# A change to a kernel

A Trainium2 kernel in raw Bass. Each change is traced through the code before it is run; then its result is given, and at the end why.

## The inputs

From the reference program:

~~~python
kernel_name = 'mk_sandwich_d2_jaxref_r8_501cb5'
~~~

The reference program's inputs, by name, type and shape:

~~~text
L0_attn_inputs: float32 [8, 1024, 128]
L0_attn_W_Q: float32 [128, 1024]
L0_attn_W_K: float32 [128, 1024]
L0_attn_W_V: float32 [128, 1024]
L0_attn_W_fc: float32 [1024, 128]
L0_attn_gamma: float32 [128]
L0_attn_beta: float32 [128]
L0_ffn_w1_w: float32 [512, 128]
L0_ffn_w1_s: float32 [512]
L0_ffn_w2_w: float32 [512, 128]
L0_ffn_w2_s: float32 [512]
L0_ffn_h1_w: float32 [512, 512]
L0_ffn_h1_s: float32 [512]
L0_ffn_h2_w: float32 [512, 512]
L0_ffn_h2_s: float32 [512]
L0_ffn_w3_w: float32 [128, 512]
L0_ffn_w3_s: float32 [128]
L1_attn_Wqkv: float32 [384, 128]
L1_attn_bqkv: float32 [384]
L1_attn_Wgate: float32 [128, 128]
L1_attn_bgate: float32 [128]
L1_attn_Wout: float32 [128, 128]
L1_attn_bout: float32 [128]
L1_attn_pos_bias: float32 [68, 16]
L1_attn_offsets: int32 [68]
L1_ffn_w1_w: float32 [512, 128]
L1_ffn_w1_s: float32 [512]
L1_ffn_w2_w: float32 [512, 128]
L1_ffn_w2_s: float32 [512]
L1_ffn_h1_w: float32 [512, 512]
L1_ffn_h1_s: float32 [512]
L1_ffn_h2_w: float32 [512, 512]
L1_ffn_h2_s: float32 [512]
L1_ffn_w3_w: float32 [128, 512]
L1_ffn_w3_s: float32 [128]
~~~

## The kernel

This version passes the check below. Parts that the changes do not touch are left out, as marked.

~~~python
import numpy as np
from contextlib import ExitStack
import concourse.bass as bass
from concourse import mybir
F32 = mybir.dt.float32
F32R = mybir.dt.float32r
I32 = mybir.dt.int32
ALU = mybir.AluOpType
ACT = mybir.ActivationFunctionType
AX = mybir.AxisListType
P = 128
B, N, D = 8, 1024, 128
NT = N // P
CH = 512
NC = N // CH
H0, DK = 16, 64
NF = H0 * DK // P
HID = 512
NB = HID // P
H1, HD = 16, 8
NG, GH = 4, 4
NOFF = 68
REACH = 192
WIN = P + REACH
# ... lines 25 to 28 left out
def f32(ap):
    return ap.bitcast(F32)
class Norm:
# ... lines 32 to 41 left out
    def statistics(self, src, tiles=range(NT)):
        for t in tiles:
            self.nc.vector.bn_stats(self.stats[:, t, :], src[:, t, 0:D]).then_inc(self.stats_done, 1)
# ... lines 45 to 48 left out
    def root(self, pool, minus_half):
        pool.wait_ge(self.moments_done, NT)
        self.nc.gpsimd.tensor_scalar(self.var_eps[:, :], self.mean_var[:, :, 1], EPS, None,
                                     ALU.add).then_inc(self.eps_added, 1)
# ... lines 53 to 55 left out
    def apply(self, dve, out, src, done, tiles=range(NT)):
        dve.wait_ge(self.moments_done, NT)
        dve.wait_ge(self.rstd_ready, 1)
        for t in tiles:
            self.nc.vector.tensor_scalar(out[:, t, 0:D], src[:, t, 0:D], self.mean_var[:, t, 0:1],
                                         self.rstd[:, t:t + 1], ALU.subtract, ALU.mult).then_inc(done, 1)
def turns(nc, sems, turn, head, tail):
# ... lines 63 to 76 left out
def split(nc, eng, hi, lo, x, done, base):
    nc.vector.tensor_copy(hi, x).then_inc(done, 1)
    eng.wait_ge(done, base + 1)
    nc.vector.tensor_tensor(lo, x, f32(hi), ALU.subtract).then_inc(done, 1)
# ... lines 81 to 86 left out
def linear_attention(nc, x_in, x_out, W_Q, W_K, W_VT, W_fc, gamma, beta, c_ident, c_headcol, c_headsel):
    with ExitStack() as ctx:
        def sb(name, shape, dt=F32):
            return ctx.enter_context(nc.sbuf_tensor("la_" + name, shape, dt))
        sems = []
        def sem(name):
            s = ctx.enter_context(nc.semaphore("la_" + name))
            sems.append(s)
            return s
        ps = ctx.enter_context(nc.psum_tensor("la_ps", [P, 8, CH], F32))
        ident = sb("ident", [P, P])
# ... lines 98 to 108 left out
        xt_hi = [sb(f"xt_hi{i}", [P, N], F32R) for i in range(2)]
# ... lines 110 to 123 left out
        w_in = sem("w_in")
# ... lines 125 to 132 left out
        k_ready = sem("k_ready")
# ... lines 134 to 152 left out
        with nc.Block() as block:
            @block.sync
            def _(sp):
                sp.dma_start(q[:, 0, :], W_Q).then_inc(w_in, 16)
                sp.dma_start(q[:, 1, :], W_K).then_inc(w_in, 16)
                sp.dma_start(wvt[:, :, :], W_VT.rearrange("(f p) d -> p f d", p=P)).then_inc(w_in, 16)
                sp.dma_start(wfc[:, :, :], W_fc.rearrange("(f p) d -> p f d", p=P)).then_inc(w_in, 16)
                sp.dma_start(ident[:, :], c_ident).then_inc(w_in, 16)
                sp.dma_start(headcol[:, :, :], c_headcol.rearrange("p (f c) -> p f c", f=NF)).then_inc(w_in, 16)
                sp.dma_start(q[:, 2, :], c_headsel).then_inc(w_in, 16)
                sp.dma_start(gamma_b[:, :], gamma.rearrange("(a d) -> a d", a=1).broadcast_to([P, D])).then_inc(w_in, 16)
                sp.dma_start(beta_b[:, :], beta.rearrange("(a d) -> a d", a=1).broadcast_to([P, D])).then_inc(w_in, 16)
# ... lines 165 to 170 left out
            def _(dve):
                nc.vector.memset(rden_hi[:, :, :, :].bitcast(F32), 0.0)
                nc.vector.memset(rden_lo[:, :, :, :].bitcast(F32), 0.0)
                dve.wait_ge(w_in, 9 * 16)
# ... lines 175 to 181 left out
            def _(pe):
                pe.wait_ge(w_in, 9 * 16)
# ... lines 184 to 195 left out
        def head_pe(pe, s, bank):
            for t in range(NT):
                pe.wait_ge(xn_ready, t + 1)
                pe.transpose(ps[:, bank + t // 4, (t % 4) * P:(t % 4 + 1) * P], xn[s][:, t, 0:D],
                             ident[:, :]).then_inc(xt_mm, 1)
        def head_act(act, s, bank):
            for c in range(NC):
                act.wait_ge(xt_mm, 4 * (c + 1))
                nc.scalar.copy(xt_hi[s][:, c * CH:(c + 1) * CH], ps[:, bank + c, :]).then_inc(xt_hi_ready, 1)
        def head_lower(dve, s, bank):
            for c in range(NC):
                dve.wait_ge(xt_hi_ready, c + 1)
                nc.vector.tensor_tensor(xt_lo[s][:, c * CH:(c + 1) * CH], ps[:, bank + c, :],
                                        f32(xt_hi[s][:, c * CH:(c + 1) * CH]), ALU.subtract).then_inc(xt_ready, 1)
        def tail_dve(dve, s):
# ... lines 211 to 217 left out
            nc.vector.tensor_tensor(z[s][:, :, :], z[s][:, :, :],
                                    beta_b[:, None, :].broadcast_to([P, NT, D]), ALU.add).then_inc(affine, 1)
# ... lines 220 to 224 left out
            nc.vector.tensor_tensor(z[s][:, :, :], x[s][:, :, :], z[s][:, :, :], ALU.add).then_inc(y_ready, 1)
# ... lines 226 to 231 left out
        def head():
# ... lines 233 to 263 left out
        def turn(k, s, has_head=True, has_tail=True):
            with nc.Block() as block:
# ... lines 266 to 283 left out
                def _(act):
                    for t in range(NT):
                        for c in range(2):
# ... lines 287 to 290 left out
                            nc.scalar.activation(kn[:, t % 2, c * CH:(c + 1) * CH], ps[:, n % 4, :],
                                                 ACT.Sigmoid).then_inc(k_ready, 1)
# ... lines 293 to 310 left out
                def _(dve):
# ... lines 312 to 323 left out
                    def invert(c):
                        dve.wait_ge(den_mm, c + 1)
                        nc.vector.tensor_scalar(den[c][:, :], ps[:, 4 + c, 0:P], DEN_EPS, None,
                                                ALU.add).then_inc(den_step, 1)
# ... lines 328 to 339 left out
                    for n in range(NF * NC):
                        c, f = n // NF, n % NF
                        dve.wait_ge(spread_mm, n + 1)
                        cols = slice(c * CH, (c + 1) * CH)
# ... lines 344 to 355 left out
                def _(pe):
# ... lines 357 to 360 left out
                    def k_times_x(t):
                        pe.wait_ge(k_ready, 2 * t + 2)
# ... lines 363 to 367 left out
                    for t in range(NT):
                        toks = slice(t * P, (t + 1) * P)
                        for c in range(2):
                            n = 2 * t + c
                            if n >= 4:
                                pe.wait_ge(k_ready, n - 3)
                            cols = slice(c * CH, (c + 1) * CH)
                            three(ps[:, n % 4, :], (xt_hi[s][:, toks], xt_lo[s][:, toks]),
                                  (wk_hi[:, cols], wk_lo[:, cols])).then_inc(k_mm, 1)
# ... lines 377 to 379 left out
                    def transpose_sums():
                        pe.wait_ge(kx_copied, NF // 2)
                        for f in range(NF):
                            pe.transpose(ps[:, 6 + f // 4, (f % 4) * P:(f % 4 + 1) * P], kx[:, f, 0:D],
                                         ident[:, :]).then_inc(kxt_mm, 1)
# ... lines 385 to 403 left out
                    for n in range(NF * NC):
                        c, f = n // NF, n % NF
                        blk, cols = slice(f * P, (f + 1) * P), slice(c * CH, (c + 1) * CH)
                        if n >= 4:
                            pe.wait_ge(q_ready, n - 3)
                        else:
                            pe.wait_ge(k_ready, 2 * NT - 3 + n)
                        three(ps[:, n % 4, :], (wq_hi[:, blk], wq_lo[:, blk]),
                              (xt_hi[s][:, cols], xt_lo[s][:, cols])).then_inc(q_mm, 1)
# ... lines 413 to 453 left out
        turns(nc, sems, turn, head, tail)
def feed_forward(nc, tag, x_in, x_out, w1t, w1s, w2t, w2s, h1t, h1s, h2t, h2s, w3t, w3s, c_ident):
    with ExitStack() as ctx:
        def sb(name, shape, dt=F32):
            return ctx.enter_context(nc.sbuf_tensor(tag + name, shape, dt))
        sems = []
        def sem(name):
            s = ctx.enter_context(nc.semaphore(tag + name))
            sems.append(s)
            return s
        ps = ctx.enter_context(nc.psum_tensor(tag + "ps", [P, 8, CH], F32))
        ident = sb("ident", [P, P])
# ... lines 466 to 468 left out
        raw = sb("raw", [P, 2 * HID + 2 * NB * HID + NB * D])
# ... lines 470 to 475 left out
        xt_hi = [sb(f"xt_hi{i}", [P, N], F32R) for i in range(2)]
# ... lines 477 to 484 left out
        w_in = sem("w_in")
# ... lines 486 to 507 left out
        with nc.Block() as block:
            @block.sync
            def _(sp):
                sp.dma_start(raw[:, 0:HID], w1t).then_inc(w_in, 16)
                sp.dma_start(raw[:, HID:o1], w2t).then_inc(w_in, 16)
                sp.dma_start(raw[:, o1:o2].rearrange("p (k o) -> p k o", k=NB),
                             h1t.rearrange("(k p) o -> p k o", p=P)).then_inc(w_in, 16)
                sp.dma_start(raw[:, o2:o3].rearrange("p (k o) -> p k o", k=NB),
                             h2t.rearrange("(k p) o -> p k o", p=P)).then_inc(w_in, 16)
                sp.dma_start(raw[:, o3:].rearrange("p (k o) -> p k o", k=NB),
                             w3t.rearrange("(k p) o -> p k o", p=P)).then_inc(w_in, 16)
                for s, src in ((s1, w1s), (s2, w2s), (s3, h1s), (s4, h2s)):
                    sp.dma_start(s[:, :], src).then_inc(w_in, 16)
                sp.dma_start(s5[:, :], w3s.rearrange("(a d) -> a d", a=1).broadcast_to([P, D])).then_inc(w_in, 16)
                sp.dma_start(ident[:, :], c_ident).then_inc(w_in, 16)
# ... lines 523 to 526 left out
            def _(dve):
                dve.wait_ge(w_in, 11 * 16)
# ... lines 529 to 534 left out
        SRC = ((None, 0, 2), (None, 1, 0))
        DST = ((0, 2, 1), (1, 0, 2))
# ... lines 537 to 540 left out
        def head_pe(pe, s):
            for t in range(NT):
                pe.wait_ge(xn_ready, t + 1)
                pe.transpose(ps[:, TR + t // 4, (t % 4) * P:(t % 4 + 1) * P], xn[:, t, :],
                             ident[:, :]).then_inc(xt_mm, 1)
        def head_act(act, s, c):
            act.wait_ge(xt_mm, 4 * (c + 1))
            nc.scalar.copy(xt_hi[s][:, c * CH:(c + 1) * CH], ps[:, TR + c, :]).then_inc(xt_hi_ready, 1)
        def head_lower(dve, s, c):
            dve.wait_ge(xt_hi_ready, c + 1)
            nc.vector.tensor_tensor(xt_lo[s][:, c * CH:(c + 1) * CH], ps[:, TR + c, :],
                                    f32(xt_hi[s][:, c * CH:(c + 1) * CH]), ALU.subtract).then_inc(xt_ready, 1)
        first, second = range(NT // 2), range(NT // 2, NT)
        def tail_step(dve, s, i):
# ... lines 555 to 564 left out
            elif i == 5:
                dve.wait_ge(z_normed, NT)
                nc.vector.tensor_tensor(z[s][:, :, :], x[s][:, :, :], z[s][:, :, :], ALU.add).then_inc(y_ready, 1)
# ... lines 568 to 579 left out
        def out_of(pe, c, t, done):
            src, toks = DST[c][2], slice(t * P, (t + 1) * P)
# ... lines 582 to 586 left out
            mm.then_inc(done, 1)
        def z_of(dve, s, c, done):
            dve.wait_ge(done, 4)
# ... lines 590 to 597 left out
        def head():
# ... lines 599 to 639 left out
        def turn(k, s, has_head=True, has_tail=True):
            with nc.Block() as block:
# ... lines 642 to 659 left out
                def _(act):
# ... lines 661 to 663 left out
                    for n in range(NB * NC):
# ... lines 665 to 667 left out
                        nc.scalar.activation(gate[:, n % 3, :], ps[:, n % 3, :], ACT.Silu,
                                             scale=s1[:, n % NB:n % NB + 1]).then_inc(gate_ready, 1)
# ... lines 670 to 672 left out
                    for n in range(2 * NB * NC):
                        stage, c, o = 1 + n // (NB * NC), n // NB % NC, n % NB
                        scale = (s3, s4)[stage - 1][:, o:o + 1]
                        act.wait_ge(hid_mm, n + 1)
                        nc.scalar.activation(hid_hi[DST[c][stage]][:, o, :], ps[:, bank_of(n), :], ACT.Gelu,
                                             scale=scale).then_inc(gelu_hi, 1)
# ... lines 679 to 682 left out
                        nc.scalar.activation(full[:, n % 3, :], ps[:, bank_of(n), :], ACT.Gelu,
                                             scale=scale).then_inc(gelu_full, 1)
# ... lines 685 to 723 left out
                def _(pe):
                    for n in range(NB * NC):
                        c, f = n // NB, n % NB
                        cols, blk = slice(c * CH, (c + 1) * CH), slice(f * P, (f + 1) * P)
                        if n >= 3:
                            pe.wait_ge(full_ready, n - 2)
                        pe.matmul(ps[:, n % 3, :], w1[:, blk], xt_hi[s][:, cols], start=True, stop=False)
                        pe.matmul(ps[:, n % 3, :], w1[:, blk], xt_lo[s][:, cols], start=False, stop=True)
                        pe.matmul(ps[:, 3 + n % 3, :], w2[:, blk], xt_hi[s][:, cols], start=True, stop=False)
                        pe.matmul(ps[:, 3 + n % 3, :], w2[:, blk], xt_lo[s][:, cols], start=False,
# ... lines 734 to 736 left out
                    for n in range(2 * NB * NC):
                        stage, c, o = 1 + n // (NB * NC), n // NB % NC, n % NB
                        w, src = (h1, h2)[stage - 1], SRC[c][stage]
# ... lines 740 to 751 left out
                        for k_ in range(NB):
                            pe.matmul(ps[:, bank_of(n), :], w[:, k_, o * P:(o + 1) * P], hid_hi[src][:, k_, :],
                                      start=(k_ == 0), stop=False)
                            mm = pe.matmul(ps[:, bank_of(n), :], w[:, k_, o * P:(o + 1) * P], hid_lo[src][:, k_, :],
# ... lines 756 to 759 left out
                    pe.wait_ge(gelu_lo, NB * NC + NB)
                    if has_head:
                        pe.wait_ge(xt_ready, 1)
                    for t in range(4):
# ... lines 764 to 770 stand in the diff
        sems = []
        def sem(name):
            s = ctx.enter_context(nc.semaphore("wa_" + name))
            sems.append(s)
            return s
        ps = ctx.enter_context(nc.psum_tensor("wa_ps", [P, 8, CH], F32))
        BY_VECTOR = (2, 2, 2, 4)
        vector_heads = [GH * g + i for g in range(NG) for i in range(BY_VECTOR[g])]
        tensor_heads = [h for h in range(H1) if h not in vector_heads]
        ident, ident_r = sb("ident", [P, P]), sb("ident_r", [P, P], F32R)
        wqk_hi, wqk_lo = sb("wqk_hi", [P, 2 * D], F32R), sb("wqk_lo", [P, 2 * D], F32R)
        wvg_hi, wvg_lo = sb("wvg_hi", [P, 2 * D], F32R), sb("wvg_lo", [P, 2 * D], F32R)
        wout = sb("wout", [P, D])
        bq, bk = sb("bq", [P, 1]), sb("bk", [P, 1])
        bvg_b, bout_b = sb("bvg_b", [P, 2 * D]), sb("bout_b", [P, D])
# ... lines 786 to 792 stand in the diff
        bias_kq_lo = sb("bias_kq_lo", [P, len(tensor_heads), WIN], F32R)
        x = [sb(f"x{i}", [P, NT, D]) for i in range(2)]
        gate = [sb(f"gate{i}", [P, NT, D]) for i in range(2)]
        xn = sb("xn", [P, NT, D])
        z = xn
        xt_hi, xt_lo = sb("xt_hi", [P, N], F32R), sb("xt_lo", [P, N], F32R)
        qk_hi, qk_lo = sb("qk_hi", [P, 2, N], F32R), sb("qk_lo", [P, 2, N], F32R)
        vp = sb("vp", [P, NT, H1, 32])
        qcat = sb("qcat", [P, NG, N], F32R)
        kz = sb("kz", [P, 3, GH, N], F32R)
        top = sb("top", [P, 2, NT, GH])
        negtop = sb("negtop", [P, NT, P])
        prob = sb("prob", [P, 3 * GH * WIN])
# ... lines 806 to 815 stand in the diff
        missing = x[1][:, :, :].rearrange("p t d -> p (t d)")[0:H1, 0:2 * TAB].rearrange("p (a n) -> p a n", a=2)
        bias_row = gate[0][:, :, :].rearrange("p t d -> p (t d)")[0:H1, 0:2 * TAB].rearrange("p (a n) -> p a n", a=2)
        turned = gate[1][:, 0, :]
        norm_in = Norm(nc, sb, sem, "norm_in")
        norm_out = Norm(nc, sb, sem, "norm_out")
        w_in = sem("w_in")
        w_ready = sem("w_ready")
        hit_ready = sem("hit_ready")
# ... lines 824 to 830 left out
        xn_ready = sem("xn_ready")
        xt_mm = sem("xt_mm")
        xt_hi_ready = sem("xt_hi_ready")
        xt_ready = sem("xt_ready")
# ... lines 835 to 843 stand in the diff
        gate_ready = sem("gate_ready")
        s_mm = sem("s_mm")
        top_taken = sem("top_taken")
        bias_added = sem("bias_added")
# ... lines 848 to 850 left out
        prob_ready = sem("prob_ready")
# ... lines 852 to 867 left out
        with nc.Block() as block:
            @block.sync
            def _(sp):
                sp.dma_start(raw[:, 0:3 * D], WqkvT).then_inc(w_in, 16)
                sp.dma_start(raw[:, 3 * D:], WgateT).then_inc(w_in, 16)
                sp.dma_start(wout[:, :], WoutT).then_inc(w_in, 16)
                sp.dma_start(bq[:, :], bqkv[0:D].rearrange("(p a) -> p a", a=1)).then_inc(w_in, 16)
                sp.dma_start(bk[:, :], bqkv[D:2 * D].rearrange("(p a) -> p a", a=1)).then_inc(w_in, 16)
                sp.dma_start(bvg_b[:, 0:D], bqkv[2 * D:].rearrange("(a d) -> a d", a=1).broadcast_to([P, D])).then_inc(w_in, 16)
                sp.dma_start(bvg_b[:, D:], bgate.rearrange("(a d) -> a d", a=1).broadcast_to([P, D])).then_inc(w_in, 16)
                sp.dma_start(bout_b[:, :], bout.rearrange("(a d) -> a d", a=1).broadcast_to([P, D])).then_inc(w_in, 16)
                sp.dma_start(pos[:, :], pos_bias).then_inc(w_in, 16)
# ... lines 880 to 886 stand in the diff
                sp.wait_ge(table_out, 16)
# ... lines 888 to 894 stand in the diff
            def _(pool):
                nc.gpsimd.memset(minus_half[:, :], -0.5)
                nc.gpsimd.memset(ones[:, :], 1.0).then_inc(w_ready, 1)
                nc.gpsimd.memset(vp[:, :, :, :], 0.0).then_inc(w_ready, 1)
                pool.wait_ge(w_ready, 2)
                nc.gpsimd.memset(vp[:, :, :, HD:HD + 1], 1.0)
# ... lines 901 to 915 stand in the diff
                    dve.wait_ge(table_mm, n + 1)
                    nc.vector.tensor_scalar(missing[:, n, :], ps[0:H1, 2 + n, 0:TAB], -1.0, FAR, ALU.add,
                                            ALU.mult).then_inc(table_step, 1)
# ... lines 919 to 924 stand in the diff
                    if n >= H1:
                        nc.vector.tensor_copy(bias_qk[:, h, :], rows_).then_inc(flip_copied, 2)
                    elif h in vector_heads:
                        nc.vector.tensor_copy(bias_kq[:, vector_heads.index(h), :], rows_).then_inc(flip_copied, 2)
                    else:
                        m = tensor_heads.index(h)
                        split(nc, dve, bias_kq_hi[:, m, :], bias_kq_lo[:, m, :], rows_, flip_copied, 2 * n)
# ... lines 932 to 938 stand in the diff
                    pe.matmul(ps[0:H1, 2 + n, 0:TAB], ones[:, :], hit[:, cols], start=True, stop=True).then_inc(table_mm, 1)
                pe.wait_ge(table_in, 3 * 16)
                for n in range(2 * H1):
                    h = n % H1
                    if n < H1:
                        src = bias_qk[:, h, :]
# ... lines 945 to 951 stand in the diff
        clear(nc, sems)
        QP = (0, 0, 1)
        KP = (0, 1, 0)
        TOPS, PROBS = 0, 1
        steps = []
        for r in range(NG + 1):
            for u in range(NT + 1):
                if r < NG and u < NT:
                    steps.append((TOPS, r, u))
                if r >= 1 and u >= 1:
                    steps.append((PROBS, r - 1, u - 1))
        place = {step: m for m, step in enumerate(steps)}
        def scores_done(kind, g, t, i):
            return GH * place[kind, g, t] + i + 1
        def added_before(g, t):
            return NT * sum(BY_VECTOR[:g]) + BY_VECTOR[g] * t
# ... lines 968 to 970 left out
        def queries_of(j):
            return min(WIN, N - P * j)
# ... lines 973 to 980 left out
        def head_pe(pe):
            for t in range(NT):
                pe.wait_ge(xn_ready, t + 1)
                pe.transpose(ps[:, TR + t // 4, (t % 4) * P:(t % 4 + 1) * P], xn[:, t, :],
                             ident[:, :]).then_inc(xt_mm, 1)
        def head_act(act):
            for c in range(NC):
                act.wait_ge(xt_mm, 4 * (c + 1))
                nc.scalar.copy(xt_hi[:, c * CH:(c + 1) * CH], ps[:, TR + c, :]).then_inc(xt_hi_ready, 1)
        def head_lower(dve):
            for c in range(NC):
                dve.wait_ge(xt_hi_ready, c + 1)
                nc.vector.tensor_tensor(xt_lo[:, c * CH:(c + 1) * CH], ps[:, TR + c, :],
                                        f32(xt_hi[:, c * CH:(c + 1) * CH]), ALU.subtract).then_inc(xt_ready, 1)
        def back(pe, done):
            for t in range(NT):
                pe.transpose(ps[:, TR + t // 4, (t % 4) * P:(t % 4 + 1) * P], ot[:, t * P:(t + 1) * P],
                             ident[:, :]).then_inc(done, 1)
        def divide(dve, g, before, turned_back, inverse, divided):
            for c in range(NC):
# ... lines 1001 to 1003 left out
                bank = ps[:, TR + c, :].rearrange("p (t i e) -> p t i e", t=4, i=GH)
                nc.vector.reciprocal(rden[:, :, :, :], bank[:, :, :, HD:HD + 1]).then_inc(inverse, 1)
                dve.wait_ge(inverse, NC * before + c + 1)
                nc.vector.tensor_tensor(
                    flat[:, 4 * c:4 * c + 4, 32 * g:32 * g + 32].rearrange("p t (i e) -> p t i e", i=GH),
                    bank[:, :, :, 0:HD], rden[:, :, :, :].broadcast_to([P, 4, GH, HD]),
                    ALU.mult).then_inc(divided, 1)
        def tail_gate(dve, s):
            divide(dve, NG - 1, 0, last_back_mm, last_rden_ready, last_flat_ready)
            dve.wait_ge(last_flat_ready, NC)
            nc.vector.tensor_tensor(flat[:, :, :], flat[:, :, :], gate[s][:, :, :], ALU.mult).then_inc(gated, 1)
        def tail_flat_t(pe):
            pe.wait_ge(gated, 1)
            for t in range(NT):
                pe.transpose(ps[:, TR + t // 4, (t % 4) * P:(t % 4 + 1) * P], flat[:, t, :],
                             ident[:, :]).then_inc(flat_t_mm, 1)
# ... lines 1020 to 1029 left out
        def tail_z(dve):
            for c in range(NC):
                dve.wait_ge(out_mm, 4 * (c + 1))
                nc.vector.tensor_tensor(z[:, 4 * c:4 * c + 4, :],
                                        ps[:, TR + c, :].rearrange("p (t d) -> p t d", t=4),
                                        bout_b[:, None, :].broadcast_to([P, 4, D]), ALU.add).then_inc(z_ready, 1)
# ... lines 1036 to 1039 left out
        def tail_residual(dve, s):
            norm_out.apply(dve, z, z, z_normed)
            dve.wait_ge(z_normed, NT)
            nc.vector.tensor_tensor(z[:, :, :], x[s][:, :, :], z[:, :, :], ALU.add).then_inc(y_ready, 1)
# ... lines 1044 to 1046 left out
        def head():
# ... lines 1048 to 1084 left out
                    back(pe, last_back_mm)
                    tail_flat_t(pe)
                    tail_out(pe)
        def turn(k, s, has_head=True, has_tail=True):
# ... lines 1089 to 1109 stand in the diff
                        sp.dma_start(x[1 - s][:, :, :], rows(x_in, k + 1)).then_inc(x_loaded, 16)
                    if has_tail:
                        sp.wait_ge(stored, 16)
                @block.gpsimd
                def _(pool):
                    nc.gpsimd.memset(f32(qcat[96:128, :, :]), 0.0).then_inc(rows_zero, 1)
# ... lines 1116 to 1121 left out
                def _(act):
                    for a, (scale, bias) in enumerate(((float(HD) ** -0.5, bq), (1.0, bk))):
                        for c in range(NC):
                            act.wait_ge(qk_mm, 2 * a + c + 1)
                            nc.scalar.activation(qk[:, a, c * CH:(c + 1) * CH], ps[:, 2 * a + c, :], ACT.Identity,
# ... lines 1127 to 1148 stand in the diff
                            act.wait_ge(pv_mm, NT * (g + 1))
                            if g >= 1 and c == 0:
                                act.wait_ge(back_mm, NT * g)
                            nc.scalar.copy(ot[:, c * CH:(c + 1) * CH], ps[:, 4 + c, :]).then_inc(ot_copied, 1)
                @block.vector
                def _(dve):
                    for n in range(2 * NC):
                        a, cols = n // NC, slice((n % NC) * CH, (n % NC + 1) * CH)
                        dve.wait_ge(qk_biased, n + 1)
                        split(nc, dve, qk_hi[:, a, cols], qk_lo[:, a, cols], qk[:, a, cols], qk_ready, 2 * n)
                    if has_tail:
                        tail_gate(dve, 1 - s)
                    for t in range(NT):
                        dve.wait_ge(vg_mm, t + 1)
                        bank = ps[:, 4 + t % 2, :]
                        nc.vector.tensor_tensor(vp[:, t, :, 0:HD], bank[:, 0:D].rearrange("p (h d) -> p h d", h=H1),
                                                bvg_b[:, 0:D].rearrange("p (h d) -> p h d", h=H1),
                                                ALU.add).then_inc(v_ready, 1)
                        nc.vector.tensor_tensor(gate[s][:, t, :], bank[:, D:2 * D], bvg_b[:, D:], ALU.add).then_inc(v_ready, 1)
                    if has_tail:
                        tail_z(dve)
                    def tops(g, t):
                        lo, skip = keys_of(t)
                        cols = P * (t + 1) - lo
# ... lines 1173 to 1182 stand in the diff
                        pair = negtop[:, :, 96:96 + 2 * GH].rearrange("p t (i a) -> p t i a", a=2)
                        dve.wait_ge(top_taken, NT * GH * (g + 1))
                        if g >= 1:
                            dve.wait_ge(top_mm, NT * g)
# ... lines 1187 to 1192 left out
                    def place_tops(g):
                        for c in range(NC):
                            dve.wait_ge(top_mm, NT * g + 4 * (c + 1))
                            nc.vector.tensor_copy(qcat[96:128, g, c * CH:(c + 1) * CH],
                                                  ps[96:128, TR + c, :]).then_inc(top_ready, 1)
                    def biases(g, j):
                        n, cols = g * NT + j, queries_of(j)
                        if n >= 3:
                            dve.wait_ge(pv_mm, n - 2)
                        for i in range(BY_VECTOR[g]):
                            dve.wait_ge(s_mm, scores_done(PROBS, g, j, i))
# ... lines 1204 to 1209 stand in the diff
                                minus_tops(r - 1)
                            if r < NG and u < NT:
                                tops(r, u)
                            if r >= 1 and u == 0:
# ... lines 1214 to 1229 left out
                def _(pe):
# ... lines 1231 to 1234 left out
                    for a in range(2):
                        for c in range(NC):
                            cols = slice(c * CH, (c + 1) * CH)
                            three(ps[:, 2 * a + c, :], (wqk_hi[:, a * D:(a + 1) * D], wqk_lo[:, a * D:(a + 1) * D]),
                                  (xt_hi[:, cols], xt_lo[:, cols])).then_inc(qk_mm, 1)
                    if has_tail:
                        back(pe, last_back_mm)
                    for t in range(NT):
# ... lines 1243 to 1245 left out
                        three(ps[:, 4 + t % 2, 0:2 * D], (xt_hi[:, toks], xt_lo[:, toks]),
                              (wvg_hi[:, :], wvg_lo[:, :])).then_inc(vg_mm, 1)
                        if t == 3 and has_tail:
                            tail_flat_t(pe)
                    if has_tail:
# ... lines 1251 to 1257 stand in the diff
                        if kind == TOPS:
                            pe.wait_ge(top_taken, GH * (NT * g + t) + i + 1)
# ... lines 1260 to 1269 stand in the diff
                                      kz[:, g % 3, i, lo:P * (t + 1)], start=True, stop=True).then_inc(s_mm, 1)
                    def scores_for_probs(g, j):
                        cols = queries_of(j)
                        for i in range(GH):
                            bank_free(place[PROBS, g, j], i)
                            out = ps[:, i, 0:cols]
                            by_vector = i < BY_VECTOR[g]
                            mm = pe.matmul(out, kz[:, g % 3, i, j * P:(j + 1) * P], qcat[:, g, j * P:j * P + cols],
                                           start=True, stop=by_vector)
                            if not by_vector:
                                m = tensor_heads.index(GH * g + i)
                                pe.matmul(out, ident_r[:, :], bias_kq_hi[:, m, 0:cols], start=False, stop=False)
                                mm = pe.matmul(out, ident_r[:, :], bias_kq_lo[:, m, 0:cols], start=False, stop=True)
                            mm.then_inc(s_mm, 1)
                    def weighted(g, j):
                        n = g * NT + j
                        pe.wait_ge(prob_ready, GH * (n + 1))
                        if g >= 1 and j == 0:
                            pe.wait_ge(ot_copied, NC * g)
                        first, last = P * j, min(N, P * j + WIN)
                        for c in range(NC):
                            a, z_ = max(first, c * CH), min(last, (c + 1) * CH)
                            if a >= z_:
                                continue
                            opens = j == (0 if c == 0 else (CH - WIN) // P + 1)
                            for i in range(GH):
                                mm = pe.matmul(ps[32 * i:32 * i + 32, 4 + c, a - c * CH:z_ - c * CH],
                                               vp[:, j, GH * g + i, :], prob_of[:, n % 3, i, a - first:z_ - first],
# ... lines 1298 to 1305 stand in the diff
                            if r >= 2 and u == 0:
                                weighted(r - 2, NT - 1)
                            if r >= 1 and u == 0:
                                pe.wait_ge(top_step, 2 * r)
                                if r >= 3:
                                    pe.wait_ge(flat_ready, NC * (r - 2))
                                elif r == 1 and has_tail:
                                    pe.wait_ge(z_ready, NC)
                                for t in range(NT):
                                    pe.transpose(ps[:, TR + t // 4, (t % 4) * P:(t % 4 + 1) * P], negtop[:, t, :],
# ... lines 1316 to 1325 stand in the diff
                            if r == NG and u == 7 and has_head:
                                pe.wait_ge(flat_ready, NC * (NG - 1))
                                head_pe(pe)
                    weighted(NG - 1, NT - 1)
        turns(nc, sems, turn, head, tail)
# ... lines 1331 to 1343 stand in the diff
    part, col = np.arange(P)[:, None], np.arange(P)[None, :]
    headcol = np.zeros((P, NF, 32), np.float32)
    headsel = np.zeros((P, NF, P), np.float32)
    for f in range(NF):
        headcol[:, f, :] = np.arange(32)[None, :] == 2 * f + part // DK
# ... lines 1349 to 1358 stand in the diff
    def take(name):
        return np.ascontiguousarray(inputs[name])
    def flip(name):
        return np.ascontiguousarray(np.asarray(inputs[name]).T)
    arrays = {"x": take("L0_attn_inputs"), "L0_WQ": take("L0_attn_W_Q"), "L0_WK": take("L0_attn_W_K"),
# ... lines 1364 to 1366 left out
              "bout": take("L1_attn_bout"), "pos_bias": take("L1_attn_pos_bias"), "offsets": take("L1_attn_offsets")}
    for layer in (0, 1):
        for w in ("w1", "w2", "h1", "h2", "w3"):
            arrays[f"L{layer}_{w}t"] = flip(f"L{layer}_ffn_{w}_w")
            scale = take(f"L{layer}_ffn_{w}_s")
            arrays[f"L{layer}_{w}s"] = scale if w == "w3" else np.ascontiguousarray(scale.reshape(NB, P).T)
    arrays.update(constants())
    nc = bacc.Bacc("TRN2", target_bir_lowering=False, num_devices=1)
    aps = {k: nc.dram_tensor(f"in_{k}", v.shape, mybir.dt.from_np(v.dtype), kind="ExternalInput").ap()
           for k, v in arrays.items()}
    out = nc.dram_tensor("out_x", (B, N, D), F32, kind="ExternalOutput").ap()
# ... lines 1378 to 1380 left out
~~~

## The check

Each version is built for the chip and then run in the instruction-level simulator with its race detector on. The run must end, and the outputs must be finite and agree with the reference within bounds. A version can fail by a data race, a semaphore race, a deadlock, NaN or inf, wrong values, a read of memory that it has not written, or a refusal by the build. The simulator fills memory that was never written with NaN and refuses most reads of bytes that still belong to an earlier tile. The race detector takes semaphore waits and drains, with what follows from them, as order. Queue order serves between TensorE's matmuls and transposes, except in the row-tile case below; on another engine it does not order a compute instruction's write after an earlier compute instruction's read, whatever the distance. It also counts as data races, when nothing orders them, two engines on one PSUM bank and 32-partition quadrant, reads included; two matmuls from different row tiles of one tiling mode into one bank and quadrant; and two Pool instructions in which different Q7 cores both read or both write the same 16 partitions, the cores being counted from each operand's start partition. A wait on an engine's compute instruction covers its earlier compute instructions. Most reads of SBUF or PSUM bytes last written under another tensor's name are refused, padding included.

## Change 1, to the kernel above

~~~diff
--- before.py
+++ after.py
@@ -764,7 +764,7 @@
                         out_of(pe, 0, t, out_mm)
         turns(nc, sems, turn, head, tail)
 def window_attention(nc, x_in, x_out, WqkvT, bqkv, WgateT, bgate, WoutT, bout, pos_bias, offsets,
-                     c_ident, c_dist, c_ones_rows, c_turned, table, parts):
+                     c_ident, c_dist, c_head_rows, c_turned, table):
     with ExitStack() as ctx:
         def sb(name, shape, dt=F32):
             return ctx.enter_context(nc.sbuf_tensor("wa_" + name, shape, dt))
@@ -786,7 +786,7 @@
         minus_half = sb("minus_half", [P, NT])
         pos, off_i, off_f = sb("pos", [NOFF, H1]), sb("off_i", [NOFF, 1], I32), sb("off_f", [NOFF, 1])
         ones = sb("ones", [NOFF, H1])
-        ones_rows = sb("ones_rows", [P, GH])
+        head_rows = sb("head_rows", [P, 2, GH])
         bias_qk = sb("bias_qk", [P, H1, WIN])
         bias_kq = sb("bias_kq", [P, len(vector_heads), WIN])
         bias_kq_hi = sb("bias_kq_hi", [P, len(tensor_heads), WIN], F32R)
@@ -806,10 +806,12 @@
         prob_of = prob[:, :].rearrange("p (a i n) -> p a i n", a=3, i=GH)
         qk = prob[:, 0:2 * N].rearrange("p (a n) -> p a n", a=2)
         flat_t = prob[:, 2 * N:3 * N]
-        junk = f32(qk_lo[:, :, :]).rearrange("p a n -> p (a n)")[:, 0:4 * WIN].rearrange("p (a n) -> p a n", a=4)
+        k_parts = [qk[:, 0, :]] + [f32(xt_hi[:, :])] * (NG - 1)
+        junk = f32(qk_lo[:, 0, 0:3 * WIN]).rearrange("p (a n) -> p a n", a=3)
         ot = sb("ot", [P, N])
         rden = sb("rden", [P, 4, GH, 1])
         flat = sb("flat", [P, NT, D])
+        last_rows = f32(qk_lo[:, :, :]).rearrange("p a n -> p (a n)")[:, 0:GH * WIN].rearrange("p (a n) -> p a n", a=GH)
         raw = x[0][:, :, :].rearrange("p t d -> p (t d)")[:, 0:4 * D]
         dist = xn[:, :, :].rearrange("p t d -> p (t d)")[0:NOFF, 0:2 * TAB]
         hit = ot[0:NOFF, 0:2 * TAB]
@@ -835,9 +837,10 @@
         qk_mm = sem("qk_mm")
         qk_biased = sem("qk_biased")
         qk_ready = sem("qk_ready")
-        parts_out = sem("parts_out")
-        q_in = sem("q_in")
-        k_in = [sem(f"k_in{i}") for i in range(3)]
+        q_in = [sem(f"q_in{i}") for i in range(2)]
+        q_lo_in = sem("q_lo_in")
+        k_in = sem("k_in")
+        k_ready = sem("k_ready")
         rows_zero = sem("rows_zero")
         vg_mm = sem("vg_mm")
         v_ready = sem("v_ready")
@@ -880,7 +883,7 @@
                 sp.dma_start(off_i[:, :], offsets.rearrange("(p a) -> p a", a=1)).then_inc(w_in, 16)
                 sp.dma_start(dist, c_dist).then_inc(w_in, 16)
                 sp.dma_start(ident[:, :], c_ident).then_inc(w_in, 16)
-                sp.dma_start(ones_rows[:, :], c_ones_rows).then_inc(w_in, 16)
+                sp.dma_start(head_rows[:, :, :], c_head_rows.rearrange("p (a i) -> p a i", a=2)).then_inc(w_in, 16)
                 sp.dma_start(turned, c_turned).then_inc(w_in, 16)
                 sp.wait_ge(table_step, 4)
                 sp.dma_start(table, bias_row).then_inc(table_out, 16)
@@ -888,7 +891,7 @@
                 heads = 3 * GH
                 for dst, n, h, nh in ((bias_qk[:, :, :], 0, 0, H1),
                                       (prob[:, :].rearrange("p (h n) -> p h n", h=heads), 1, 0, heads),
-                                      (junk, 1, heads, H1 - heads)):
+                                      (last_rows, 1, heads, H1 - heads)):
                     src = bass.AP(table.tensor, (2 * h + n) * TAB + 1, [[1, P], [2 * TAB, nh], [1, WIN]])
                     sp.dma_start(dst, src).then_inc(table_in, 16)
             @block.gpsimd
@@ -901,15 +904,12 @@
                 nc.gpsimd.memset(negtop[:, :, :], 0.0)
             @block.vector
             def _(dve):
-                nc.vector.memset(kz[:, :, :, :].bitcast(F32), 0.0).then_inc(hit_ready, 1)
                 dve.wait_ge(w_in, 14 * 16)
                 nc.vector.tensor_copy(off_f[:, :], off_i[:, :]).then_inc(hit_ready, 1)
-                dve.wait_ge(hit_ready, 2)
+                dve.wait_ge(hit_ready, 1)
                 nc.vector.tensor_scalar(hit, dist, off_f[:, 0:1], None, ALU.is_equal).then_inc(hit_ready, 1)
-                for i in range(GH):
-                    nc.vector.tensor_scalar(kz[:, :, i, :], f32(kz[:, :, i, :]), ones_rows[:, i:i + 1], None, ALU.add)
-                split(nc, dve, wqk_hi[:, :], wqk_lo[:, :], raw[:, 0:2 * D], hit_ready, 3)
-                split(nc, dve, wvg_hi[:, :], wvg_lo[:, :], raw[:, 2 * D:], hit_ready, 5)
+                split(nc, dve, wqk_hi[:, :], wqk_lo[:, :], raw[:, 0:2 * D], hit_ready, 2)
+                split(nc, dve, wvg_hi[:, :], wvg_lo[:, :], raw[:, 2 * D:], hit_ready, 4)
                 nc.vector.tensor_scalar(bq[:, :], bq[:, :], float(HD) ** -0.5, None, ALU.mult)
                 nc.vector.tensor_copy(ident_r[:, :], ident[:, :])
                 for n in range(2):
@@ -919,6 +919,11 @@
                     dve.wait_ge(table_step, 2 * n + 1)
                     nc.vector.tensor_tensor(bias_row[:, n, :], ps[0:H1, n, 0:TAB], missing[:, n, :],
                                             ALU.add).then_inc(table_step, 1)
+                nc.vector.memset(f32(kz[96:128, :, :, :]), 0.0).then_inc(hit_ready, 1)
+                dve.wait_ge(hit_ready, 7)
+                for i in range(GH):
+                    nc.vector.tensor_scalar(kz[96:128, :, i, :], f32(kz[96:128, :, i, :]), head_rows[96:128, 1, i:i + 1],
+                                            None, ALU.add)
                 for n in range(2 * H1):
                     dve.wait_ge(flip_mm, n + 1)
                     h, rows_ = n % H1, ps[:, 4 + n % 4, 0:WIN]
@@ -932,7 +937,7 @@
             @block.tensor
             def _(pe):
                 pe.wait_ge(w_ready, 1)
-                pe.wait_ge(hit_ready, 3)
+                pe.wait_ge(hit_ready, 2)
                 for n in range(2):
                     cols = slice(n * TAB, (n + 1) * TAB)
                     pe.matmul(ps[0:H1, n, 0:TAB], pos[:, :], hit[:, cols], start=True, stop=True)
@@ -945,7 +950,7 @@
                     elif h < 3 * GH:
                         src = prob[:, h * WIN:(h + 1) * WIN]
                     else:
-                        src = junk[:, h - 3 * GH, :]
+                        src = last_rows[:, h - 3 * GH, :]
                     if n >= 4:
                         pe.wait_ge(flip_copied, 2 * (n - 3))
                     pe.matmul(ps[:, 4 + n % 4, 0:WIN], turned, src, start=True, stop=True).then_inc(flip_mm, 1)
@@ -1089,21 +1094,23 @@
             with nc.Block() as block:
                 @block.sync
                 def _(sp):
+                    def move(dst, part_of, a, g, done, those=range(3)):
+                        for r in those:
+                            src = (qk_hi, qk_lo)[part_of[r]]
+                            sp.dma_start(dst[32 * r:32 * r + 32], f32(src[32 * g:32 * g + 32, a, :])).then_inc(done, 16)
+                    sp.wait_ge(qk_ready, 4)
+                    move(f32(qcat[:, 0, :]), QP, 0, 0, q_in[0])
                     sp.wait_ge(qk_ready, 8)
-                    sp.dma_start(parts[0].rearrange("a p n -> p a n"), f32(qk_hi[:, :, :])).then_inc(parts_out, 16)
-                    sp.dma_start(parts[1].rearrange("a p n -> p a n"), f32(qk_lo[:, :, :])).then_inc(parts_out, 16)
-                    sp.wait_ge(parts_out, 32)
-                    for r in range(3):
-                        sp.dma_start(f32(qcat[32 * r:32 * r + 32, :, :]),
-                                     parts[QP[r], 0].rearrange("(g r) n -> r g n", g=NG)).then_inc(q_in, 16)
-                    for g in range(NG):
-                        if g == 3:
-                            sp.wait_ge(s_mm, scores_done(PROBS, 0, NT - 1, GH - 1))
-                        for r in range(3):
-                            for i in range(GH):
-                                row = 32 * g + HD * i
-                                sp.dma_start(f32(kz[32 * r + HD * i:32 * r + HD * (i + 1), g % 3, i, :]),
-                                             parts[KP[r], 1, row:row + HD, :]).then_inc(k_in[g % 3], 16)
+                    move(k_parts[0], KP, 1, 0, k_in)
+                    for g in range(1, NG):
+                        move(f32(qcat[:, g, :]), QP, 0, g, q_lo_in, (2,))
+                    for g in range(1, NG):
+                        move(f32(qcat[:, g, :]), QP, 0, g, q_in[1], (0, 1))
+                    for g in range(1, NG):
+                        sp.wait_ge(vg_mm, NT)
+                        if g >= 2:
+                            sp.wait_ge(k_ready, GH * g)
+                        move(k_parts[g], KP, 1, g, k_in)
                     if has_tail:
                         tail_store(sp, k - 1)
                     if has_head:
@@ -1127,22 +1134,33 @@
                                                  bias=bias[:, 0:1], scale=scale).then_inc(qk_biased, 1)
                     if has_tail:
                         tail_act(act)
+                    def keys_apart(g):
+                        act.wait_ge(k_in, 3 * 16 * (g + 1))
+                        if g == 3:
+                            act.wait_ge(s_mm, scores_done(PROBS, 0, NT - 1, GH - 1))
+                        for i in range(GH):
+                            nc.scalar.activation(kz[0:96, g % 3, i, :], k_parts[g][0:96, :], ACT.Identity,
+                                                 scale=head_rows[0:96, 0, i:i + 1]).then_inc(k_ready, 1)
+                    keys_apart(0)
                     act.wait_ge(v_ready, 2 * NT)
                     nc.scalar.activation(gate[s][:, :, :], gate[s][:, :, :], ACT.Sigmoid).then_inc(gate_ready, 1)
+                    keys_apart(1)
+                    keys_apart(2)
                     for g in range(NG):
                         for j in range(NT):
                             n = g * NT + j
-                            cols = queries_of(j)
+                            cols, nv = queries_of(j), BY_VECTOR[g]
+                            if (g, j) == (1, 2):
+                                keys_apart(3)
                             if n >= 3:
                                 act.wait_ge(pv_mm, n - 2)
-                            for i in range(GH):
-                                if i < BY_VECTOR[g]:
-                                    act.wait_ge(bias_added, added_before(g, j) + i + 1)
-                                    src = prob_of[:, n % 3, i, 0:cols]
-                                else:
-                                    act.wait_ge(s_mm, scores_done(PROBS, g, j, i))
-                                    src = ps[:, i, 0:cols]
-                                nc.scalar.activation(prob_of[:, n % 3, i, 0:cols], src, ACT.Exp).then_inc(prob_ready, 1)
+                            for i in range(nv, GH):
+                                act.wait_ge(s_mm, scores_done(PROBS, g, j, i))
+                                nc.scalar.activation(prob_of[:, n % 3, i, 0:cols], ps[:, i, 0:cols],
+                                                     ACT.Exp).then_inc(prob_ready, 1)
+                            act.wait_ge(bias_added, added_before(g, j) + nv)
+                            nc.scalar.activation(prob_of[:, n % 3, 0:nv, 0:cols], prob_of[:, n % 3, 0:nv, 0:cols],
+                                                 ACT.Exp).then_inc(prob_ready, nv)
                             if g == NG - 1 and j == NT - 2 and has_head:
                                 head_act(act)
                         for c in range(NC):
@@ -1173,10 +1191,10 @@
                         for i in range(GH):
                             used = GH * (NT * g + t) + i
                             dve.wait_ge(s_mm, scores_done(TOPS, g, t, i))
-                            if used >= 4:
-                                dve.wait_ge(top_taken, used - 3)
+                            if used >= 3:
+                                dve.wait_ge(top_taken, used - 2)
                             nc.vector.tensor_tensor_reduce(
-                                out=junk[:, i, 0:cols], in0=ps[:, i, 0:cols], in1=bias_qk[:, GH * g + i, skip:WIN],
+                                out=junk[:, used % 3, 0:cols], in0=ps[:, i, 0:cols], in1=bias_qk[:, GH * g + i, skip:WIN],
                                 scale=1.0, scalar=-FAR, op0=ALU.add, op1=ALU.max,
                                 accum_out=top[:, g % 2, t, i:i + 1]).then_inc(top_taken, 1)
                     def minus_tops(g):
@@ -1204,6 +1222,8 @@
                             nc.vector.tensor_tensor(prob_of[:, n % 3, i, 0:cols], ps[:, i, 0:cols],
                                                     bias_kq[:, vector_heads.index(GH * g + i), 0:cols],
                                                     ALU.add).then_inc(bias_added, 1)
+                    dve.wait_ge(q_in[0], 3 * 16)
+                    dve.wait_ge(q_lo_in, 16 * (NG - 1))
                     for r in range(NG + 1):
                         for u in range(NT + 1):
                             if r >= 1 and u == 0:
@@ -1251,7 +1271,7 @@
                         tail_out(pe)
                     pe.wait_ge(qk_biased, 2 * NC)
                     pe.wait_ge(v_ready, 2 * NT)
-                    pe.wait_ge(q_in, 3 * 16)
+                    pe.wait_ge(q_in[0], 3 * 16)
                     pe.wait_ge(rows_zero, 1)
                     def bank_free(m, i):
                         kind, g, t = steps[m - 1]
@@ -1260,10 +1280,12 @@
                         elif i < BY_VECTOR[g]:
                             pe.wait_ge(bias_added, added_before(g, t) + i + 1)
                         else:
-                            pe.wait_ge(prob_ready, GH * (NT * g + t) + i + 1)
+                            pe.wait_ge(prob_ready, GH * (NT * g + t) + i - BY_VECTOR[g] + 1)
                     def scores_for_tops(g, t):
                         lo, _ = keys_of(t)
                         for i in range(GH):
+                            if t == 0:
+                                pe.wait_ge(k_ready, GH * g + i + 1)
                             if place[TOPS, g, t] >= 1:
                                 bank_free(place[TOPS, g, t], i)
                             pe.matmul(ps[:, i, 0:P * (t + 1) - lo], qcat[:, g, t * P:(t + 1) * P],
@@ -1298,8 +1320,9 @@
                                                start=opens, stop=(j == NT - 1), skip_group_check=True)
                         mm.then_inc(pv_mm, 1)
                     for r in range(NG + 1):
-                        if r < NG:
-                            pe.wait_ge(k_in[r % 3], 12 * 16 * (r // 3 + 1))
+                        if r == 1:
+                            pe.wait_ge(q_lo_in, 16 * (NG - 1))
+                            pe.wait_ge(q_in[1], 2 * 16 * (NG - 1))
                         for u in range(NT + 1):
                             if r < NG and u < NT:
                                 scores_for_tops(r, u)
@@ -1316,10 +1339,10 @@
                                                  ident[:, :]).then_inc(top_mm, 1)
                             if r >= 1 and u == 1:
                                 pe.wait_ge(top_ready, NC * r)
+                            if r >= 1 and u >= 2:
+                                weighted(r - 1, u - 2)
                             if r >= 1 and u >= 1:
                                 scores_for_probs(r - 1, u - 1)
-                            if r >= 1 and u >= 2:
-                                weighted(r - 1, u - 2)
                             if r >= 2 and u == 3:
                                 pe.wait_ge(ot_copied, NC * (r - 1))
                                 back(pe, back_mm)
@@ -1331,13 +1354,12 @@
 def build(nc, a, out):
     mid = [nc.dram_tensor(f"x_after_{i}", (B, N, D), F32).ap() for i in range(3)]
     table = nc.dram_tensor("bias_by_distance", (H1, 2, TAB), F32).ap()
-    parts = nc.dram_tensor("q_k_parts", (2, 2, P, N), F32).ap()
     linear_attention(nc, a["x"], mid[0], a["L0_WQ"], a["L0_WK"], a["L0_WVT"], a["L0_Wfc"], a["gamma"], a["beta"],
                      a["ident"], a["headcol"], a["headsel"])
     for layer, x_in, x_out in ((0, mid[0], mid[1]), (1, mid[2], out)):
         if layer == 1:
             window_attention(nc, mid[1], mid[2], a["WqkvT"], a["bqkv"], a["WgateT"], a["bgate"], a["WoutT"], a["bout"],
-                             a["pos_bias"], a["offsets"], a["ident"], a["dist"], a["ones_rows"], a["turned"], table, parts)
+                             a["pos_bias"], a["offsets"], a["ident"], a["dist"], a["head_rows"], a["turned"], table)
         w = {k: a[f"L{layer}_{k}"] for k in ("w1t", "w1s", "w2t", "w2s", "h1t", "h1s", "h2t", "h2s", "w3t", "w3s")}
         feed_forward(nc, f"ff{layer}_", x_in, x_out, c_ident=a["ident"], **w)
 def constants():
@@ -1349,10 +1371,12 @@
         headsel[:, f, :] = part % 32 == 2 * f + col // DK
     e = np.arange(TAB, dtype=np.float32) - P
     dist = np.concatenate([e, REACH - e])[None, :].repeat(NOFF, 0)
-    ones_rows = (part // 2 == 48 + np.arange(GH)[None, :]).astype(np.float32)
+    head = np.arange(GH)[None, :]
+    own, takes_max = (part < 96) & (part % 32 // HD == head), part // 2 == 48 + head
+    head_rows = np.concatenate([own, takes_max], 1).astype(np.float32)
     return {"ident": np.eye(P, dtype=np.float32), "turned": np.eye(P, dtype=np.float32)[::-1].copy(),
             "headcol": headcol.reshape(P, -1), "headsel": headsel.reshape(P, -1),
-            "dist": np.ascontiguousarray(dist), "ones_rows": ones_rows}
+            "dist": np.ascontiguousarray(dist), "head_rows": head_rows}
 def kernel(**inputs):
     import concourse.bacc as bacc
     from concourse.bass_utils import run_bass_kernel_spmd as run
~~~

### Trace

Step 1. Hunks in order.
- Signature: `parts` is dropped and `c_head_rows` is added.
- SBUF: `head_rows` [P,2,GH] is new. `k_parts` aliases `qk[:, 0, :]` (in `prob`) for group 0 and `xt_hi` for groups 1 to 3. `junk` becomes three slots in the q half of `qk_lo`, and `last_rows` takes its setup role.
- Semaphores: `q_in[0..1]`, `q_lo_in`, one `k_in` and `k_ready` replace `parts_out`, `q_in` and three `k_in`.
- Setup: DMA targets are renamed, the `kz` memset shrinks to partitions 96-127 and moves later, and `hit_ready` is renumbered.
- SP: direct SBUF-to-SBUF moves replace the DRAM trip.
- ACT: `keys_apart` is new, and exponentials of vector heads are merged.
- DVE: `junk` has three slots, and there are two new waits.
- PE: waits change, and `weighted` moves ahead of `scores_for_probs`.
- `build` and `constants`: `parts` is gone and `head_rows` is made.

Step 2. Do the `hit_ready` numbers still agree? The `off_f` copy gives 1 and `hit` gives 2, and the PE waits for 2. The splits with bases 2 and 4 reach 4 and 6. The memset gives 7, and `dve.wait_ge(hit_ready, 7)` precedes the adds into `kz[96:128]`. The sequence is consistent.

Step 3. `head_rows` is [P,8] in DRAM: four columns `own`, then four `takes_max`, viewed with `a=2`. Index 0 picks rows under 96 with `part % 32 // 8 == i`. Index 1 picks rows 96+2i and 97+2i, the same rows as `ones_rows`. The loading DMA is still one of the 14 counted by `w_in`. Nothing is off here.

Step 4. Is every `kz` row written before the matmuls? Rows 96-127 are written in setup. Rows 0-95 come from the activation over `kz[0:96, g % 3, i, :]`, for all four i, with scale 1 or 0 per partition. Its input is filled by `move` for r = 0, 1, 2, that is rows 0-31, 32-63 and 64-95. ACT may read and write SBUF, and a per-partition pointer scale is a form that the Trainium skill's ScalarE page gives for ACTIVATE.

Step 5. Does `junk` overwrite q parts still to be moved? It spans 3*320 = 960 elements of `qk_lo[:, 0]`, within 1024. Low q parts are read only for r = 2. Group 0 is counted by `q_in[0]`, and groups 1-3 by `q_lo_in`. The DVE waits for 48 on each, the full totals, before the loop. Low k parts lie in `qk_lo[:, 1]` and are untouched. Slot reuse: at used = 3 the wait is `top_taken` >= 1, the earlier writer of slot 0. `last_rows` needs 1280 of 2048 elements and lives only in setup.

Step 6. Reuse of the staging buffers as data. Group 0 lands in `prob[:, 0:1024]` after `qk_ready` 8, when all four splits have read `qk`. Exponentials write that area only after `s_mm` of PROBS(0,0), which follows TOPS(0,0), which waited for `k_ready`. That chain orders the write. Groups 1-3 land in `xt_hi` after `vg_mm` 8, when the PE has finished reading it. At g = 2 SP waits `k_ready` 8, and at g = 3 it waits 12, so the earlier reads are finished. `head_act` overwrites `xt_hi` only behind `xt_mm`, after the PE has passed the `k_ready` waits of group 3.

Step 7. Count `k_in`. Each `move` issues three DMAs of 16, all on `k_in`. ACT waits `act.wait_ge(k_in, 3 * 16 * (g + 1))`: 48, 96, 144, 192. Can a later group's increments arrive while an earlier group is still in flight?
- g = 3: SP waits `k_ready` 12, so ACT has passed 144. Separated.
- g = 2: SP waits `k_ready` 8, so ACT has passed 96. Separated.
- g = 1: SP runs `sp.wait_ge(vg_mm, NT)` and `if g >= 2` skips the `k_ready` wait.

Does `vg_mm` = 8 imply that group 0's moves have landed? The printed vg matmuls read `xt_hi`, `xt_lo` and `wvg`. Their banks are freed by DVE additions behind `v_ready`, and the DVE waits there on `qk_biased` and `vg_mm`, never on `k_in`. ACT's contribution, `qk_biased`, comes before `keys_apart(0)`. Lines 1243-1245 are left out, but `k_ready` and the single `k_in` are new in this diff and no changed line adds them there. So nothing connects the two.

Step 8. Follow it. Group 0's three DMAs are issued after `qk_ready` 8. SP then issues nine q moves and, once `vg_mm` is 8, group 1's three moves on the same `k_in`. ACT's wait for 48 can then be met by, say, 40 from group 0 and 8 from group 1. The Trainium skill's DMA page warns of exactly this: two DMAs in flight on one semaphore can fill each other's count, and completion is not FIFO per issuing engine. The SP queue therefore closes nothing. `keys_apart(0)` may read a part of `qk[:, 0, :]` that has not arrived. The removed code used three `k_in` semaphores, with group 3 gated by `s_mm`, so it did not have this overlap.

Step 9. The other counts. `q_in[0]`, `q_in[1]` and `q_lo_in` are each waited for at their totals (48, 96, 48), so no mix is possible.

Step 10. `prob_ready`: for nv = 2 the PSUM heads give 4n+1 and 4n+2, and the merged instruction adds 2. `bank_free` for i = 2 asks 4n+1. For nv = 4 the merged one adds 4. `weighted` asks 4(n+1). These agree.

Step 11. Deadlock? `keys_apart(3)` at (1,2) waits for `s_mm` of PROBS(0,7), issued by the PE at r = 1, u = 8. ACT reaches (1,2) for scores issued at r = 2, u = 3, so it is already behind. TOPS of group 3 needs `k_ready` 13 only at r = 3. `weighted(r-1, u-2)` uses scores issued one step earlier. No cycle appears.

Step 12. Weighing. Data placement, counts and operand rules hold. One fault remains: group 1's increments on `k_in` are not ordered with ACT's wait for group 0. It is structural in every turn, whatever the timing, and a detector of waits that different increments can meet should report it. The unordered read of `qk[:, 0, :]` by `keys_apart(0)` is the same fault seen as a data race, and ranks second. The forecast is a semaphore race.

Verdict before the run: it fails with a semaphore race (chance of passing: 17 in 100).

### Result

The version failed with a semaphore race.

~~~text
SemaphoreRace: SP (I-6811) increments semaphore 198:wa_k_in from 48 to 64 and is not ordered after Activation (I-6844)'s wait for it >= 48, which can be met by SP (I-6798) (incremented it to 16), SP (I-6799) (incremented it to 32), SP (I-6800) (incremented it to 48) and also by SP (I-6799) (incremented it to 32), SP (I-6800) (incremented it to 48) and this update: on hardware the wait may pass after either.
~~~

## Trying a fix

Steps 7 and 8 found it: I-6798 to I-6800 are group 0's moves, I-6811 (48 to 64) the first of group 1's, and I-6844 the wait in `keys_apart(0)`. The repair can hold group 1 behind that wait; `k_ready` 4 does, as 8 and 12 do later.

~~~diff
--- before.py
+++ after.py
@@ -1109,6 +1109,5 @@
                     for g in range(1, NG):
                         sp.wait_ge(vg_mm, NT)
-                        if g >= 2:
-                            sp.wait_ge(k_ready, GH * g)
+                        sp.wait_ge(k_ready, GH * g)
                         move(k_parts[g], KP, 1, g, k_in)
                     if has_tail:
~~~

With `k_ready` at 4, ACT has passed its wait for 48, so all of group 1's increments come after it; groups 2 and 3 already had this order. The new risk is a deadlock: `keys_apart(0)` needs only group 0's moves and earlier ACT work, which the printed lines never tie to later SP moves. Part of `tail_act` is unprinted, and the first message may have hidden another fault, but both weigh little. Chance of passing: 85 in 100.

The patched version passed the check.

The run confirms that the skipped wait at g = 1 was the fault and that no deadlock follows; the patched version was not run on a chip. The whole definition of `tail_act` is left out, not a part of it; the pass shows that no deadlock comes from it in the simulator. The patch cures the fault. It gives up the overlap of group 1's key moves with group 0's moves and `keys_apart(0)`. One semaphore per group is another place to mend, since each wait would then ask that semaphore's full total of 48.

## Why change 1 failed

A cumulative wait on one DMA semaphore is safe only if each later increment is ordered after that wait, or after the increments it counted. The message reports that group 1's first increment is not ordered after the wait and can take the place of one of group 0's in meeting it; `sp.wait_ge(vg_mm, NT)` supplies neither order.

A run on a chip could go wrong too: by the Trainium skill's DMA page, `keys_apart(0)` could read rows of `qk[:, 0, :]` not yet landed (not run).

Before the change, groups 0 to 2 had a `k_in` semaphore each, and group 3 reused the first behind an `s_mm` wait.

The trace in hindsight. The forecast was right, by the right cause: steps 7 and 8 decided it. Recounted, these hold: three DMAs of 16 per group and waits of 48, 96, 144 and 192; `q_in[0]` 48, `q_in[1]` 96, `q_lo_in` 48; `prob_ready` 4n+4. Step 7 rested partly on left-out lines 1243-1245, and the message settles that they give no order. The unordered read of `qk[:, 0, :]` in step 12 is the same fault; in the patched version only group 0's three DMAs can meet the wait for 48. The pass also bears out steps 6, 10 and 11 in the simulator.

To carry over. When several batches of DMAs share one completion semaphore with cumulative waits, check for each batch that its increments are ordered after the consumer's wait for the batch before, or after the increments which that wait counts; a guard that starts only at a later batch leaves the first pair open.
